# A change to a kernel

A Trainium2 kernel in raw Bass. Each change is traced through the code before it is run; then its result is given, and at the end why.

## The kernel

This version passes the check below. Parts that the changes do not touch are left out, as marked.

~~~python
from contextlib import ExitStack
import concourse.bass as bass
from concourse import mybir
F32 = mybir.dt.float32
F32R = mybir.dt.float32r
BF16 = mybir.dt.bfloat16
I32 = mybir.dt.int32
ALU = mybir.AluOpType
ACT = mybir.ActivationFunctionType
AX = mybir.AxisListType
P = 128
B, N, E = 8, 512, 256
TPB = N // P
NT = B * TPB
EC = E // P
D0 = 64
NX = 8
TOP0, TOP1 = 2, 1
INTER = 352
SI = 704
HID = 1024
NBLK0 = NT * TOP0 + NX - 1
NBLK1 = NT * TOP1 + NX - 1
H, DH = 16, 16
G = 4
SLOT = 64
EPS = 1e-5
MASKED = -3.0e38
class Lane:
    def __init__(self, sem):
        self.sem, self.count, self.todo, self.seen = sem, 0, [], {}
    def wait(self, *marks):
        for sem, value in marks:
            if self.seen.get(sem.name, 0) < value:
                self.seen[sem.name] = value
                self.todo.append(lambda e, sem=sem, value=value: e.wait_ge(sem, value))
    def do(self, emit):
        self.todo.append(emit)
    def mark(self, emit):
        self.count += 1
        self.todo.append(lambda e: emit(e).then_inc(self.sem, 1))
        return (self.sem, self.count)
    def dma(self, channel, emit):
        channel[1] += 16
        self.todo.append(lambda e: emit(e).then_inc(channel[0], 16))
        return (channel[0], channel[1])
class Ring:
    def __init__(self, slots, readers=None):
        self.slots, self.readers, self.at = slots, {} if readers is None else readers, 0
        self.taken = set()
    def take(self, lane):
        slot = self.slots[self.at % len(self.slots)]
        self.at += 1
        assert slot not in self.taken, slot
        self.taken.add(slot)
        for part in slot if isinstance(slot, tuple) else (slot,):
            lane.wait(*self.readers.get(part, ()))
        return slot
    def give(self, slot, *marks):
        self.taken.remove(slot)
        for part in slot if isinstance(slot, tuple) else (slot,):
            self.readers[part] = marks
def pipeline(n, steps):
    for t in range(n + len(steps) - 1):
        for k in reversed(range(len(steps))):
            if 0 <= t - k < n:
                steps[k](t - k)
def build(nc, a, out):
    ctx = ExitStack()
    with ctx:
        def sb(name, shape, dt=F32):
            return ctx.enter_context(nc.sbuf_tensor(name, shape, dt))
        def sem(name):
            return ctx.enter_context(nc.semaphore(name))
        def channel(name):
            return [sem(name), 0]
        X = sb("X", [P, NT, E])
        ARENA = 32768
        arena_at = nc.sbuf_base
        arena = sb("arena", [P, ARENA])
        def over(name, word, shape, dt):
            return nc.alloc_sbuf_tensor_at(name, shape, dt, offset=arena_at + 4 * word)
# ... lines 83 to 88 left out
        before = sb("before", [P, P])
# ... lines 90 to 115 left out
        normed = [nc.dram_tensor(f"normed{l}", [NT * P, E], F32, kind="Internal").ap() for l in range(2)]
        resid = nc.dram_tensor("resid", [NT * P, E], F32, kind="Internal").ap()
        results = nc.dram_tensor("results", [NBLK0 * P, E], F32, kind="Internal").ap()
        psum = ctx.enter_context(nc.psum_tensor("psum", [P, 8, 512], F32))
        bank_readers = {}
        def banks(slots):
            return Ring(slots, bank_readers)
# ... lines 123 to 135 left out
        def carve(t, at, *shape):
            n = 1
            for s in shape:
                n *= s
            v = t[:, at:at + n]
            names = "abcd"[:len(shape)]
            if len(shape) > 1:
                v = v.rearrange(f"p ({' '.join(names)}) -> p {' '.join(names)}",
                                **{k: s for k, s in zip(names, shape)})
            return v
        wu0 = carve(arena, 0, NX, EC, 2 * INTER)
        DC = 3
        IC = [P, P, INTER - 2 * P]
        wd0 = carve(arena, 11264, NX, DC, E)
        sgu = carve(arena, 17408, EC, 2, SI)
        SC = [P] * 5 + [SI - 5 * P]
# ... lines 152 to 217 left out
        def norm_stats(b):
            for t in range(b * TPB, (b + 1) * TPB):
                tile_stats(t)
            norm_scale(b)
        def tile_stats(t):
            dve.wait(k_resid[t])
            k_stats[t] = dve.mark(lambda e: e.bn_stats(stats[:, t % (2 * TPB), :], X[:, t, :]))
        def norm_scale(b):
            ts = range(b * TPB, (b + 1) * TPB)
            dve.wait(k_stats[ts[-1]])
            for t in ts:
                m = dve.mark(lambda e, t=t: e.bn_aggr(mv[:, t, :], stats[:, t % (2 * TPB), :]))
            dve.wait(m)
            s = slice(b * TPB, (b + 1) * TPB)
            m = dve.mark(lambda e: e.tensor_scalar(veps[:, s], mv[:, s, 1], EPS, None, ALU.add))
            pool.wait(m)
            k_rstd[b] = pool.mark(lambda e: e.tensor_tensor(rstd[:, s], veps[:, s], minus_half[:, s], ALU.pow))
        def norm_apply(t, dst):
            dve.wait(k_rstd[t // TPB])
            return dve.mark(lambda e: e.tensor_scalar(dst, X[:, t, :], mv[:, t, 0:1], rstd[:, t:t + 1],
                                                      ALU.subtract, ALU.mult))
# ... lines 239 to 241 left out
        def norm_batch(b, ring):
            s = ring.take(dve)
            for t in range(TPB):
                m = norm_apply(b * TPB + t, xn[:, s, t, :])
            return s, m
        def keep_normed(l, b, s, k):
            sp.wait(k)
            return sp.dma(c_norm_out[s], lambda e: e.dma_start(
                normed[l].rearrange("(b t p) c -> p b t c", p=P, t=TPB)[:, b, :, :], xn[:, s, :, :]))
# ... lines 251 to 277 left out
        def a_norm(b):
            st[b]["xn"] = norm_batch(b, xn_ring)
        def a_turn(b):
            s, k = st[b]["xn"]
            xs = xnT_ring.take(act)
            dve.wait(*xnT_ring.readers.get(xs, ()))
            st[b]["xnT"] = xs, transpose_batch(s, k, xnT[:, xs, :, :], tr_banks, xn_ring)
# ... lines 285 to 324 left out
        def a_fold(b):
            s, k = st[b]["en"]
            pe.wait(k)
            bk = a_banks.take(pe)
            m = pe.mark(lambda e: e.matmul(psum[0:D0, bk, 0:E], en_sb[0:D0, s, :], w_o, start=True, stop=True))
            en_readers.give(s, m)
            q = ew_readers.take(act)
            act.wait(m)
            k = act.mark(lambda e: e.activation(ew_sb[0:D0, q, :], psum[0:D0, bk, 0:E], ACT.Copy, scale=scale))
            a_banks.give(bk, k)
            st[b]["ew"] = q, k
# ... lines 336 to 370 left out
        def m_norm(b):
            s, k = norm_batch(b, xn_ring)
            st[b]["xn2"] = s, k, keep_normed(0, b, s, k)
        def m_turn(b):
            s, k, kept = st[b]["xn2"]
            st[b]["kept"] = kept
            st[b]["xnT_all"] = transpose_batch(s, k, xnT_all[:, b, :, :], tr_banks, xn_ring, kept)
        def m_gate(b):
            st[b]["gate"] = gate(0, b, xnT_all[:, b, :, :], st[b]["xnT_all"], a_banks)[1]
# ... lines 380 to 387 left out
            def step(emit):
                m = dve.mark(emit)
                dve.wait(m)
                return m
# ... lines 392 to 500 left out
        def invert(l, ring, at, kept):
            top, nblk = (TOP0, TOP1)[l], (NBLK0, NBLK1)[l]
            CH = 4
# ... lines 504 to 569 left out
        NC = len(SC)
# ... lines 571 to 614 left out
        def run(todo):
            for step in sorted(todo):
                for _, f, args in sorted(todo[step], key=lambda x: x[0]):
                    f(*args)
        def at(todo, step, rank, f, *args):
            todo.setdefault(step, []).append((rank, f, args))
        def load_attention_weights():
            sp.wait(*[m for marks in qT_readers.readers.values() for m in marks])
            sp.dma(c_wc, lambda e: e.dma_start(w_qkv, a["wqkvT"].rearrange("(c p) n -> p c n", p=P)))
            found["wc"] = sp.dma(c_wc, lambda e: e.dma_start(w_p, a["wpT"].rearrange("(c p) n -> p c n", p=P)))
        def find_rows(l, k_gate, ring, at_route, at_invert, kept):
            yield from route(l, k_gate, ring, at_route)
            yield from invert(l, ring, at_invert, kept)
        finder = []
        def find_some(n):
            if not finder:
                finder.append(find_rows(0, st[B - 1]["gate"], a_banks, 2048, 0, [st[b]["kept"] for b in (B - 2, B - 1)]))
            for _ in range(n):
                next(finder[0], None)
        ab = {}
        A_STEPS = [norm_stats, a_norm, a_turn, a_qkv, a_energy, a_fold, a_out, norm_stats, m_norm, m_turn, m_gate]
        PACE, LEAD = 3, 11
# ... lines 637 to 650 left out
        def load_rows(l, b, ring, xs, k_all):
            s = ring.take(pool)
            pool.wait(*k_all)
            return s, pool.dma(c_rows[s], lambda e: e.indirect_dma_start(
                out=xs[:, s, :], out_offset=None, in_=normed[l],
                in_offset=bass.IndirectOffsetOnAxis(ap=token_of[:, l, b:b + 1], axis=0)))
        def turn_rows(s, k, xs, xsT, bring, tring, ring):
            pe.wait(k)
            bk = bring.take(pe)
            for c in range(EC):
                emit = lambda e, c=c: e.transpose(psum[:, bk, c * P:(c + 1) * P], xs[:, s, c * P:(c + 1) * P], ident[:, :])
                m = pe.mark(emit) if c else pe.do(emit)
            ring.give(s, m)
            q = tring.take(act)
            act.wait(m)
            k = act.mark(lambda e: e.activation(xsT[:, q, :], psum[:, bk, 0:E], ACT.Copy))
            bring.give(bk, k)
            return q, k
        def keep_result(b, bk, m, y, y_ring, bring):
            s = y_ring.take(dve)
            dve.wait(m)
            k = dve.mark(lambda e: e.tensor_copy(y[:, s, :], psum[:, bk, 0:E]))
            bring.give(bk, k)
            sp.wait(k)
            k = sp.dma(c_res[s], lambda e: e.dma_start(results[b * P:(b + 1) * P, :], y[:, s, :]))
            y_ring.give(s, k)
            return k
# ... lines 678 to 688 left out
            def load(b):
                if b < 3:
                    pool.wait(k_resid[NT - 1])
                it[b]["xs"] = load_rows(0, b, rx, xs, all_normed)
            def turn(b):
                if b == 0:
                    act.wait(k_resid[NT - 1])
                it[b]["xsT"] = turn_rows(*it[b]["xs"], xs, xsT, t_banks, rt, rx)
# ... lines 697 to 700 left out
                def emit_up(e):
                    x = e.value_load(blk_expert[0:1, 0, b:b + 1], min_val=0, max_val=NX - 1)
                    for u in range(2):
                        for c in range(EC):
                            m = e.matmul(psum[:, pair[u], 0:INTER], xsT[:, q, c * P:(c + 1) * P],
                                         wu0[:, bass.ds(x, 1), c, u * INTER:(u + 1) * INTER],
                                         start=(c == 0), stop=(c == EC - 1))
                    return m
# ... lines 709 to 736 left out
                def emit_down(e):
                    x = e.value_load(blk_expert[0:1, 0, b:b + 1], min_val=0, max_val=NX - 1)
                    for c in range(DC):
                        m = e.matmul(psum[:, bk, 0:E], aT[0:IC[c], q, c * P:(c + 1) * P],
                                     wd0[0:IC[c], bass.ds(x, 1), c, :], start=(c == 0), stop=(c == DC - 1))
                    return m
# ... lines 743 to 749 left out
        def fetch(t, j):
            s = got_ring.take(pool)
            pool.wait(*k_res0)
            k = pool.dma(c_gath[s], lambda e: e.indirect_dma_start(
                out=c_got[:, s, :], out_offset=None, in_=results,
                in_offset=bass.IndirectOffsetOnAxis(ap=slot_of[:, j, t:t + 1], axis=0)))
            got[t, j] = s, k
        def add_fetched(t, j):
            s, k = got[t, j]
            dve.wait(k, k_resid[t])
            k = dve.mark(lambda e: e.scalar_tensor_tensor(
                X[:, t, :], c_got[:, s, :], top_w[:, j, t:t + 1], X[:, t, :], ALU.mult, ALU.add))
            got_ring.give(s, k)
            k_resid[t] = k
        got, got_ring = {}, Ring([0, 1])
        ROWS_S, ROWS_T = 3 * DH, 3 * DH + 2
        NG = H // G
# ... lines 767 to 779 left out
        O_BANK = banks([7])
# ... lines 781 to 785 left out
        def window(i):
            return max(i - 1, 0) * P, min(i + 2, TPB) * P
# ... lines 788 to 798 left out
        def c_norm(b, *tiles):
            if tiles[0] == 0:
                ct[b]["xn_slot"] = xn_ring.take(dve)
            s = ct[b]["xn_slot"]
            for t in tiles:
                k = norm_apply(b * TPB + t, xn[:, s, t, :])
            ct[b]["xn"] = s, k
        def c_turn(b):
            s, k = ct[b]["xn"]
            pool.wait(k, k_bias)
            t0 = b * TPB
            kb = pool.mark(lambda e: e.tensor_tensor(
                X[:, t0:t0 + TPB, :], X[:, t0:t0 + TPB, :],
                b_p[:, :].rearrange("p (o c) -> p o c", o=1).broadcast_to([P, TPB, E]), ALU.add))
            for t in range(TPB):
                k_resid[t0 + t] = kb
            xs = xnT_ring.take(act)
            dve.wait(*xnT_ring.readers.get(xs, ()))
            ct[b]["xnT"] = xs, transpose_batch(s, k, xnT[:, xs, :, :], s_banks, xn_ring)
# ... lines 818 to 853 left out
        def c_low(b, t):
            s, q_in, k_in, qv, kv, ka = ct[b]["hi", t]
            dve.wait(ka)
            dve.do(lambda e: e.tensor_tensor(qv[:, :, 1, :], q_in, qv[:, :, 0, :].bitcast(F32), ALU.subtract))
            kd = dve.mark(lambda e: e.tensor_tensor(kv[:, :, 2, :], k_in, kv[:, :, 0, :].bitcast(F32), ALU.subtract))
            qkv_ring.give(s, ka, kd)
            ct[b]["rows"] = ka, kd
        def rows_to_cols(src, p, dst, lane):
            bk = s_banks.take(pe)
            for t in range(TPB):
                emit = lambda e, t=t: e.transpose(psum[:, bk, t * P:(t + 1) * P], src(t).bitcast(F32), ident[:, :])
                m = pe.mark(emit) if t == TPB - 1 else pe.do(emit)
            lane.wait(m)
            if lane is act:
                k = act.mark(lambda e: e.activation(dst[:, p, :], psum[:, bk, :], ACT.Copy))
            else:
                k = dve.mark(lambda e: e.tensor_copy(dst[:, p, :], psum[:, bk, :]))
            s_banks.give(bk, k)
            return m, k
        def u_cols(u, of, i):
            b, g = divmod(u, NG)
            p = 2 * g + i
            qs = ct[b]["q"]
            pe.wait(*ct[b]["rows"])
            lane = act if of == "k" else dve
            lane.wait(*cols_readers.get(g, ()))
            if of == "k":
                m, k = rows_to_cols(lambda t: k_rows[:, t, p * P:(p + 1) * P], p, kT, lane)
                if p == H // 2 - 1:
                    k_ring.give(ct[b]["k"], m)
            else:
                m, k = rows_to_cols(lambda t: q_rows[:, qs, t, p * P:(p + 1) * P], p, qT, lane)
            un[u].setdefault("cols", []).append(k)
        cols_readers = {}
        def u_scores(u, i, hd):
            b, g = divmod(u, NG)
            lo, hi = window(i)
            w, off = hi - lo, i * P - lo
            pe.wait(*un[u]["cols"])
            p, r = 2 * g + hd // 2, SLOT * (hd % 2)
            bk = s_banks.take(pe)
            m = pe.mark(lambda e: e.matmul(
                psum[:, bk, 0:w], qT[r:r + ROWS_S, p, i * P:(i + 1) * P], kT[r:r + ROWS_S, p, lo:hi],
                start=True, stop=True))
            js = masked_ring.take(dve)
            dve.wait(m)
            k = dve.mark(lambda e: e.tensor_tensor_reduce(
                masked[:, js, 0:w], psum[:, bk, 0:w], mask[:, P - off:P - off + w], 1.0, MASKED,
                ALU.add, ALU.max, mx[:, b % 2, i, G * g + hd:G * g + hd + 1]))
            masked_ring.give(js, k)
            s_banks.give(bk, k)
            un[u]["mx"] = k
        def u_maxima(u):
            b, g = divmod(u, NG)
            qs = ct[b]["q"]
            m_in = mx[:, b % 2, :, G * g:G * g + G]
            rows_of = q_rowsv[:, qs, :, G * g:G * g + G, :]
            dve.wait(un[u]["mx"])
            k = dve.mark(lambda e: e.tensor_scalar(rows_of[:, :, :, ROWS_S], m_in, -1.0, None, ALU.mult))
            dve.wait(k)
            k = dve.mark(lambda e: e.scalar_tensor_tensor(
                rows_of[:, :, :, ROWS_S + 1], m_in, -1.0, rows_of[:, :, :, ROWS_S].bitcast(F32), ALU.mult, ALU.subtract))
            un[u]["maxima"] = k
        def u_cols_again(u, i):
            b, g = divmod(u, NG)
            p = 2 * g + i
            qs = ct[b]["q"]
            pe.wait(un[u]["maxima"])
            m, k = rows_to_cols(lambda t: q_rows[:, qs, t, p * P:(p + 1) * P], p, qT, act)
            if p == H // 2 - 1:
                q_ring.give(qs, m)
            un[u].setdefault("cols2", []).append(k)
        def u_exp(u, j, hd):
            b, g = divmod(u, NG)
            lo, hi = window(j)
            w = hi - lo
            if hd == 0:
                un[u]["pT", j] = pT_ring.take(act)
            s = un[u]["pT", j]
            pe.wait(*un[u]["cols2"])
            p, r = 2 * g + hd // 2, SLOT * (hd % 2)
            bk = s_banks.take(pe)
            m = pe.mark(lambda e: e.matmul(
                psum[:, bk, 0:w], kT[r:r + ROWS_T, p, j * P:(j + 1) * P], qT[r:r + ROWS_T, p, lo:hi],
                start=True, stop=True))
            act.wait(m)
            k = act.mark(lambda e: e.activation(
                pT[:, s, hd, 0:w], psum[:, bk, 0:w], ACT.Exp, scale=1.0 / E ** 0.5))
            s_banks.give(bk, k)
            if hd < G - 1:
                return
            if j == TPB - 1:
                cols_readers[g] = (m,)
            pool.wait(k)
            if j > 0:
                k = pool.mark(lambda e: e.affine_select(
                    out=pT[:, s, :, 0:P], in_=pT[:, s, :, 0:P], compare_op=ALU.is_ge, fill=0.0, base=0,
                    pattern=[[0, G], [1, P]], channel_multiplier=-1))
            if j < TPB - 1:
                k = pool.mark(lambda e: e.affine_select(
                    out=pT[:, s, :, w - P:w], in_=pT[:, s, :, w - P:w], compare_op=ALU.is_ge, fill=0.0, base=0,
                    pattern=[[0, G], [-1, P]], channel_multiplier=1))
            un[u]["pT", j] = s, k
        def u_values(u, j):
            b, g = divmod(u, NG)
            lo, hi = window(j)
            s, k = un[u]["pT", j]
            vs = ct[b]["v"]
            if j == 0:
                un[u]["o"] = O_BANK.take(pe)
            bk = un[u]["o"]
            pe.wait(k, ct[b]["k_v"])
            for hh in range(G):
                emit = lambda e, hh=hh: e.matmul(
                    psum[32 * hh:32 * hh + 32, bk, lo:hi], v32[:, vs, j, G * g + hh, :], pT[:, s, hh, 0:hi - lo],
                    start=(j == 0), stop=(j == TPB - 1), skip_group_check=True)
                m = pe.mark(emit) if hh == G - 1 else pe.do(emit)
            pT_ring.give(s, m)
            if j == TPB - 1:
                if g == NG - 1:
                    v_ring.give(vs, m)
                oT_ring.take(act)
                act.wait(m)
                k = act.mark(lambda e: e.activation(oT, psum[:, bk, :], ACT.Copy))
                O_BANK.give(bk, k)
                un[u]["oT"] = k
        def u_out(u):
            b, g = divmod(u, NG)
            pe.wait(un[u]["oT"])
            bk = s_banks.take(pe)
            for t in range(TPB):
                emit = lambda e, t=t: e.transpose(psum[:, bk, t * P:(t + 1) * P], oT[:, t * P:(t + 1) * P], ident[:, :])
                m = pe.mark(emit) if t == TPB - 1 else pe.do(emit)
            oT_ring.give(0, m)
            if g == 0:
                o_ring.take(dve)
            v = psum[:, bk, :].rearrange("p (t h f) -> p t h f", t=TPB, h=G)
            rec_ring.take(dve)
            dve.wait(m)
            k = dve.mark(lambda e: e.reciprocal(rec, v[:, :, :, DH]))
            dve.wait(k)
            k = dve.mark(lambda e: e.tensor_tensor(
                o[:, :, G * DH * g:G * DH * (g + 1)].rearrange("p t (h d) -> p t h d", h=G), v[:, :, :, 0:DH],
                rec.rearrange("p t (h i) -> p t h i", i=1).broadcast_to([P, TPB, G, DH]), ALU.mult))
            s_banks.give(bk, k)
            rec_ring.give(0, k)
            ct[b]["o"] = k
        def c_project(b, c):
            pe.wait(ct[b]["o"])
            if c == 0:
                oT2_ring.take(act)
            bk = s_banks.take(pe)
            for t in range(TPB):
                emit = lambda e, t=t: e.transpose(
                    psum[:, bk, t * P:(t + 1) * P], o[:, t, c * P:(c + 1) * P], ident[:, :])
                m = pe.mark(emit) if t == TPB - 1 else pe.do(emit)
            act.wait(m)
            k = act.mark(lambda e: e.activation(oT2[:, c, :], psum[:, bk, :], ACT.Copy))
            s_banks.give(bk, k)
            if c == EC - 1:
                o_ring.give(0, m)
            ct[b]["oT2"] = k
        def c_residual(b, half):
            pe.wait(ct[b]["oT2"])
            bk = s_banks.take(pe)
            for t in (2 * half, 2 * half + 1):
                for c in range(EC):
                    emit = lambda e, t=t, c=c: e.matmul(
                        psum[:, bk, (t % 2) * E:(t % 2 + 1) * E], oT2[:, c, t * P:(t + 1) * P], w_p[:, c, :],
                        start=(c == 0), stop=(c == EC - 1))
                    m = pe.mark(emit) if t % 2 and c else pe.do(emit)
            t0 = b * TPB + 2 * half
            dve.wait(m, k_resid[t0])
            k = dve.mark(lambda e: e.tensor_tensor(
                X[:, t0:t0 + 2, :].rearrange("p t c -> p (t c)"), X[:, t0:t0 + 2, :].rearrange("p t c -> p (t c)"),
                psum[:, bk, :], ALU.add))
            s_banks.give(bk, k)
            k_resid[t0] = k_resid[t0 + 1] = k
            if half == 0:
                return
            oT2_ring.give(0, m)
            ct[b]["projected"] = (m,)
            sp.wait(k)
            ct[b]["stored"] = sp.dma(c_resid, lambda e: e.dma_start(
                resid.rearrange("(b t p) c -> p b t c", p=P, t=TPB)[:, b, :, :], X[:, b * TPB:(b + 1) * TPB, :]))
        def d_norm(b, *tiles):
            c_norm(b, *tiles)
            if tiles[-1] == TPB - 1:
                s, k = ct[b]["xn"]
                ct[b]["xn4"] = s, k, keep_normed(1, b, s, k)
        def d_turn(b):
            s, k, ct[b]["kept"] = ct[b]["xn4"]
            xs = xnT_ring.take(act)
            dve.wait(*xnT_ring.readers.get(xs, ()))
            ct[b]["xnT4"] = xs, transpose_batch(s, k, xnT[:, xs, :, :], s_banks, xn_ring, ct[b]["kept"])
        def d_gate(b):
            xs, ks = ct[b]["xnT4"]
            m, ct[b]["gate"] = gate(1, b, xnT[:, xs, :, :], ks, s_banks)
            xnT_ring.give(xs, m)
        k_w = {}
        def load_expert(x):
            sp.wait(*arena_free(x))
            sp.dma(c_w1[x], lambda e: e.dma_start(w1[:, x, :, :], a["w1"][x].rearrange("(c p) n -> p c n", p=P)))
            k_w[x] = sp.dma(c_w1[x], lambda e: e.dma_start(w2[:, x, :, :], a["w2"][x].rearrange("(c p) n -> p c n", p=P)))
        def arena_free(x):
            if x < 2:
                return q_ring.readers[x]
            if x == 2:
                return k_ring.readers[0]
            if x in (3, 4):
                return cols_readers[NG - 1]
            return v_ring.readers[0] + v_ring.readers[1] + (ct[B - 1]["projected"] if x == NX - 1 else ())
        NU = B * NG
        cc = {}
        LOW = -2
        R_COLS, R_EXP, R_VAL, R_AGAIN, D_AGAIN, R_OUT, R_PROJ, D_PROJ, R_QKV = 0.7, 0.5, 2.8, 1.9, 1, 2.7, 1.7, 1, 2.6
        PRE = 4 * NG
        for b in range(B):
            s0 = (b - 1) * PRE - 1
            for i in range(TPB * TOP0):
                t, j = b * TPB + i // TOP0, i % TOP0
                at(cc, s0 - 1 + i, 9, fetch, t, j)
                at(cc, s0 + i, 8, add_fetched, t, j)
                if j == TOP0 - 1:
                    at(cc, s0 + i, 8.5, tile_stats, t)
            at(cc, s0 + 7, 9, norm_scale, b)
            at(cc, s0 + 8, 7, c_norm, b, 0, 1)
            at(cc, s0 + 9, 7, c_norm, b, 2, 3)
            at(cc, s0 + 10, 1.6, c_turn, b)
            for t in range(TPB):
                at(cc, s0 + 11 + t, R_QKV, c_qkv, b, t)
                at(cc, s0 + 12 + t, LOW, c_low, b, t)
        for u in range(NU):
            b, g = divmod(u, NG)
            for n, (of, i) in enumerate((("k", 0), ("k", 1), ("q", 0), ("q", 1))):
                at(cc, 4 * u - 2, n + R_COLS, u_cols, u, of, i)
            for i in range(TPB):
                for hd in range(G):
                    at(cc, 4 * u + i, hd, u_scores, u, i, hd)
                    at(cc, 4 * (u + 1) + i + 1, hd + R_EXP, u_exp, u, i, hd)
                at(cc, 4 * (u + 1) + i + 3, R_VAL, u_values, u, i)
            at(cc, 4 * (u + 1), -1, u_maxima, u)
            for i in range(2):
                at(cc, 4 * (u + 1), R_AGAIN + i * D_AGAIN, u_cols_again, u, i)
            at(cc, 4 * (u + 1) + 7, R_OUT, u_out, u)
            if g == NG - 1:
                s1 = 4 * (u + 1) + 8
                for c in range(EC):
                    at(cc, s1, R_PROJ + D_PROJ * c, c_project, b, c)
                for half in range(TPB // 2):
                    at(cc, s1 + 1, R_PROJ + D_PROJ * half, c_residual, b, half)
                for t in range(TPB):
                    at(cc, s1 + 1 + t // 2, 8, tile_stats, b * TPB + t)
                at(cc, s1 + 2, 9, norm_scale, b)
                at(cc, s1 + 3, 7, d_norm, b, 0, 1)
                at(cc, s1 + 4, 7, d_norm, b, 2, 3)
                at(cc, s1 + 5, 1.6, d_turn, b)
                at(cc, s1 + 5, 9, d_gate, b)
        end = 4 * NU
        at(cc, end - 4, 10, load_expert, 2)
        at(cc, end - 12, 10, load_expert, (B - 2) % 2)
        at(cc, end + 1, 10, load_expert, (B - 1) % 2)
        for x in (3, 4):
            at(cc, end + 5, 10, load_expert, x)
        for x in (5, 6, 7):
            at(cc, end + 10, 10, load_expert, x)
        run(cc)
        for _ in find_rows(1, ct[B - 1]["gate"], s_banks, 4096, 0, [ct[b]["kept"] for b in (B - 2, B - 1)]):
            pass
        k_expert1, k_token1 = found["expert", 1], found["token", 1]
        def experts1():
            h = carve(work, 0, 2, HID)
            hT = carve(work, 2048, 2, HID)
            xs = carve(work, 4096, 3, E)
            xsT = carve(work, 4864, 2, E)
            xr = carve(work, 5376, 4, E)
            y = carve(work, 6400, 3, E)
            rx, rt, rh, ra, rr, ry = (Ring(list(range(n))) for n in (3, 2, 2, 2, 4, 3))
            x_banks, u_banks, t_banks, o_banks = banks([6]), banks([(0, 1), (2, 3)]), banks([(4, 5)]), banks([7])
            it = [dict() for _ in range(NBLK1)]
            k_done = {}
            kept = [k_token1, k_expert1, ct[B - 1]["stored"]] + [ct[b]["kept"] for b in (B - 2, B - 1)]
            HC = HID // P
            def load(b):
                it[b]["xs"] = load_rows(1, b, rx, xs, kept)
            def load_residual(b):
                s = rr.take(pool)
                it[b]["xr"] = s, pool.dma(c_xrow[s], lambda e: e.indirect_dma_start(
                    out=xr[:, s, :], out_offset=None, in_=resid,
                    in_offset=bass.IndirectOffsetOnAxis(ap=token_of[:, 1, b:b + 1], axis=0)))
            def turn(b):
                it[b]["xsT"] = turn_rows(*it[b]["xs"], xs, xsT, x_banks, rt, rx)
            def up(b):
                q, k = it[b]["xsT"]
                pe.wait(k, k_w[min(b, NX - 1)], k_expert1)
                pair = u_banks.take(pe)
                def emit_up(e):
                    x = e.value_load(blk_expert[0:1, 1, b:b + 1], min_val=0, max_val=NX - 1)
                    for u in range(2):
                        for c in range(EC):
                            m = e.matmul(psum[:, pair[u], :], xsT[:, q, c * P:(c + 1) * P],
                                         w1[:, bass.ds(x, 1), c, u * N:(u + 1) * N],
                                         start=(c == 0), stop=(c == EC - 1))
                    return m
                m = pe.mark(emit_up)
                rt.give(q, m)
                s = rh.take(act)
                act.wait(m)
                k = act.mark(lambda e: e.activation(
                    h[:, s, :], psum[:, pair[0]:pair[0] + 2, :].rearrange("p a n -> p (a n)"), ACT.Gelu_apprx_tanh))
                u_banks.give(pair, k)
                it[b]["h"] = s, k
            def turn_h(b):
                s, k = it[b]["h"]
                pe.wait(k)
                pair = t_banks.take(pe)
                for c in range(HC):
                    emit = lambda e, c=c: e.transpose(psum[:, pair[c // 4], (c % 4) * P:(c % 4 + 1) * P],
                                                      h[:, s, c * P:(c + 1) * P], ident[:, :])
                    m = pe.mark(emit) if c % 4 == 3 else pe.do(emit)
                    if c == 3:
                        m0 = m
                rh.give(s, m)
                q = ra.take(dve)
                dve.wait(m0)
                kd = dve.mark(lambda e: e.tensor_copy(hT[:, q, 0:N], psum[:, pair[0], :]))
                dve.wait(m)
                kd = dve.mark(lambda e: e.tensor_copy(hT[:, q, N:2 * N], psum[:, pair[1], :]))
                t_banks.give(pair, kd)
                it[b]["hT"] = q, kd
            def down(b):
                q, k = it[b]["hT"]
                pe.wait(k)
                bk = o_banks.take(pe)
                def emit_down(e):
                    x = e.value_load(blk_expert[0:1, 1, b:b + 1], min_val=0, max_val=NX - 1)
                    for c in range(HC):
                        m = e.matmul(psum[:, bk, 0:E], hT[:, q, c * P:(c + 1) * P], w2[:, bass.ds(x, 1), c, :],
                                     start=(c == 0), stop=(c == HC - 1))
                    return m
                m = pe.mark(emit_down)
                ra.give(q, m)
                r, k = it[b]["xr"]
                s = ry.take(dve)
                dve.wait(m, k)
                k = dve.mark(lambda e: e.tensor_tensor(y[:, s, :], psum[:, bk, 0:E], xr[:, r, :], ALU.add))
                o_banks.give(bk, k)
                rr.give(r, k)
                pool.wait(k)
                k_done[s] = pool.dma(c_out[s], lambda e: e.indirect_dma_start(
                    out=out.rearrange("b n c -> (b n) c"),
                    out_offset=bass.IndirectOffsetOnAxis(ap=token_out[:, b:b + 1], axis=0),
                    in_=y[:, s, :], in_offset=None, bounds_check=NT * P - 1, oob_is_err=False))
                ry.give(s, k_done[s])
            pipeline(NBLK1, [load, lambda b: None, lambda b: (turn(b), load_residual(b)), up, turn_h, down])
            return list(k_done.values())
        sp.wait(*experts1())
        @block.tensor
        def _(e):
            for f in pe.todo:
                f(e)
        @block.scalar
        def _(e):
            for f in act.todo:
                f(e)
        @block.vector
        def _(e):
            for f in dve.todo:
                f(e)
        @block.gpsimd
        def _(e):
            for f in pool.todo:
                f(e)
        @block.sync
        def _(e):
            for f in sp.todo:
                f(e)
def kernel(**inputs):
    import numpy as np
    import concourse.bacc as bacc
    from concourse.bass_utils import run_bass_kernel_spmd
    g = {k: np.asarray(v) for k, v in inputs.items()}
    arrays = {
        "x": g["L0_attn_x"],
        "wkvT": np.concatenate([g["L0_attn_wk"], g["L0_attn_wv"]]).T,
        "wqT": g["L0_attn_wq"].T,
        "woT": g["L0_attn_wo"].T,
        "gate0T": g["L0_ffn_gate_w"].T,
        "wg": g["L0_ffn_wg"], "wu": g["L0_ffn_wu"], "wd": g["L0_ffn_wd"],
        "swg": g["L0_ffn_swg"], "swu": g["L0_ffn_swu"], "swd": g["L0_ffn_swd"],
        "wqkvT": np.concatenate([g["L1_attn_Wq"], g["L1_attn_Wk"], g["L1_attn_Wv"]]).T,
        "bqkv": np.concatenate([g["L1_attn_bq"], g["L1_attn_bk"], g["L1_attn_bv"]]),
        "wpT": g["L1_attn_Wp"].T, "bp": g["L1_attn_bp"],
        "w1": g["L1_ffn_W1"], "w2": g["L1_ffn_W2"], "gate1": g["L1_ffn_Wg"], "bg": g["L1_ffn_bg"],
    }
    arrays = {f"in_{k}": np.ascontiguousarray(v) for k, v in arrays.items()}
    nc = bacc.Bacc("TRN2", target_bir_lowering=False, num_devices=1)
    aps = {k[3:]: nc.dram_tensor(k, v.shape, mybir.dt.from_np(v.dtype), kind="ExternalInput").ap()
           for k, v in arrays.items()}
    out = nc.dram_tensor("out", arrays["in_x"].shape, F32, kind="ExternalOutput").ap()
    build(nc, aps, out)
    return run_bass_kernel_spmd(nc, [arrays], core_ids=[0]).results[0]["out"]
~~~

## The check

Each version is built for the chip and then run in the instruction-level simulator with its race detector on. The run must end, and the outputs must be finite and agree with the reference within bounds. A version can fail by a data race, a semaphore race, a deadlock, NaN or inf, wrong values, a read of memory that it has not written, or a refusal by the build. The simulator fills memory that was never written with NaN and refuses most reads of bytes that still belong to an earlier tile.

## Change 1, to the kernel above

~~~diff
--- before.py
+++ after.py
@@ -1065,8 +1065,8 @@
             return v_ring.readers[0] + v_ring.readers[1] + (ct[B - 1]["projected"] if x == NX - 1 else ())
         NU = B * NG
         cc = {}
-        LOW = -2
-        R_COLS, R_EXP, R_VAL, R_AGAIN, D_AGAIN, R_OUT, R_PROJ, D_PROJ, R_QKV = 0.7, 0.5, 2.8, 1.9, 1, 2.7, 1.7, 1, 2.6
+        LOW = 1.2
+        R_COLS, R_EXP, R_VAL, R_AGAIN, D_AGAIN, R_OUT, R_PROJ, D_PROJ, R_QKV = 0.7, 0.5, 1.8, 1.9, 1, 2.7, 1.7, 1, 3.6
         PRE = 4 * NG
         for b in range(B):
             s0 = (b - 1) * PRE - 1
~~~

### Trace

1. Hunk lines.
   - `LOW`: -2 to 1.2, the rank of `c_low(b, t)` at step `s0 + 12 + t`. It touches `qv`, `kv`, `qkv_ring` and `ct[b]["rows"]`.
   - `R_VAL`: 2.8 to 1.8, the rank of `u_values`. It touches `pT_ring`, `O_BANK` (bank 7), `v_ring` and `oT_ring`.
   - `R_QKV`: 2.6 to 3.6, the rank of `c_qkv(b, t)` at step `s0 + 11 + t`. It touches the q, k, v and qkv rings and `s_banks`.
   - No shape or new operand appears; only emission order moves, by `sorted(todo[step], key=lambda x: x[0])`.

2. `R_VAL` first. `u_values(u, j)` sits at step 4u+7+j and `u_exp(u, j, ·)` at 4u+5+j, two steps earlier, so `un[u]["pT", j]` is set. `pT_ring.take` runs at rank 0.5, before both 1.8 and 2.8, so takes and gives alternate as before. `O_BANK.take` at 4u+7 follows the give of unit u-1 at 4u+6. `oT_ring` is taken at 4u+10, and `u_out(u)` gives it at 4u+11, before the take at 4u+14. Nothing is lost.

3. `R_QKV`. Does a ring taken in `c_qkv` find its slot free? The body is left out. On the printed side, `c_low(b, t)` gives the `qkv_ring` slot at `s0+12+t` rank 1.2, before `c_qkv(b, t+1)` at the same step, rank 3.6. For k, `k_ring.give` happens in `u_cols(4b+3, "k", 1)` at step 16b+10, rank 1.7. The next batch's first `c_qkv` is at 16(b+1)-17+11 = 16b+10, rank 3.6, after it. The last value read of batch b-1 is at 16b+6, while batch b+1's first `c_qkv` is at 16b+10. The later rank suits every one of these gives.

4. `LOW`. With `s0 = (b - 1) * PRE - 1` = 16b-17, `c_low` runs at steps 16b-5, 16b-4, 16b-3 and 16b-2 for t = 0..3. The first unit of the batch is u = 4b, and its `u_cols` run at step 4u-2 = 16b-2, ranks 0.7 (k,0), 1.7 (k,1), 2.7 (q,0) and 3.7 (q,1). So at step 16b-2 the order is now `u_cols(4b, "k", 0)` and then `c_low(b, 3)`. With -2 the order was the other way.

5. What does the early `u_cols` wait for? `pe.wait(*ct[b]["rows"])` takes the tuple left by the last `c_low`, here tile 2: `ct[b]["rows"] = ka, kd`. The key exists, so the build does not stop. `rows_to_cols` then transposes `k_rows[:, t, p * P:(p + 1) * P]` for every t in `range(TPB)`, tile 3 included. Tile 3's low part is written only by `kd = dve.mark(... kv[:, :, 2, :] ...)` in `c_low(b, 3)`, queued afterwards. That `kv` is a view of `k_rows` tile t is set in the left-out `c_qkv`; the name `rows` and the wait in `u_cols` agree with it.

6. Does some other wait order the two? Take b = 1, step 14. `u_scores` of u = 3, i = 2, hd = 1 has rank 1, between 0.7 and 1.2. Its matmul follows the transposes on PE, where the Trainium skill's TensorE page says matmuls complete in program order, and `dve.wait(m)` holds DVE before `c_low`. The read is thus ordered before the write, and the transposes take tile 3's low part as an earlier batch left it. For b ≥ 1 the result is stale columns in `kT`.

7. Now b = 0, step -2. `u_scores` begins at step 0, so no score lies between. Fetches of batch 1 at that step have rank 9. On DVE, `c_low(0, 3)` waits only `ka`, the ACT mark of tile 3's rows. On PE the transposes wait tile 2's `ka, kd` and the bank readers in `s_banks.take`. The ACT lane's `act.wait(m)` on the transposes comes after that `ka`, so it does not hold DVE. PE's read of `k_rows` tile 3 and DVE's write of its low part therefore have no order either way. The four later transposes of p = 1 and the q columns come after rank 1.2 and use the right marks; only p = 0 of k is exposed.

8. Could an unwritten read come first? Whether those bytes were cleared or held arena data earlier lies in left-out lines, so that is not decided here.

9. Ranking. The first batch has an SBUF access pair with no ordering, met before the stale values of batch 1 could reach an output. The forecast is a data race between PE's transpose of `k_rows` tile 3 and DVE's low-part write; wrong values and an unwritten read are the lesser alternatives.

Verdict before the run: it fails with a data race (chance of passing: 3 in 100).

### Result

The version failed with a data race.

~~~text
RaceCondition: Single-core race (core 0)
WRITE(k_rows_50) without proper synchronization with prior op READ(k_rows_50) which is PE instruction #1674, but this WRITE is only synchronized with PE instructions through #1668.
Prior Instruction I-6577 :  PE Matmult out=[dt.float32@psum_set+1920:[[4096, 128], [1, 128]]] in=[dt.float32@ident_set:[[128, 128], [1, 128]], dt.float32@k_rows_50_set+3072:[[4096, 128], [1, 128]]] start_tensor_calc=True stop_tensor_calc=True is_transpose=True tile_size=(128, 128) tile_position=(0, 0)  update:S[s_pe]++1
Current Instruction I-16020 : ACT Activation out=[dt.float32r@k_rows_50_set+3072:[[4096, 128], [64, 16], [1, 32]]] in=[dt.float32@work_set+4864:[[8192, 128], [16, 16], [0, 2], [1, 16]], 0, 1, 0] func=ActivationFunctionType.Copy  update:S[s_act]++1
~~~

## Trying a fix

Steps 5 and 7 found the missing order: `LOW = 1.2` makes `u_cols` wait on tile 2's `rows`. PE #1674 reads `k_rows` tile 3 at +3072; the reported writer is likely `c_qkv`'s ACT Copy, synchronized through #1668, rather than DVE's low part. Publishing tile 3 first covers both.

~~~diff
--- before.py
+++ after.py
@@ -1066,5 +1066,5 @@
         NU = B * NG
         cc = {}
-        LOW = 1.2
+        LOW = 0.6
         R_COLS, R_EXP, R_VAL, R_AGAIN, D_AGAIN, R_OUT, R_PROJ, D_PROJ, R_QKV = 0.7, 0.5, 1.8, 1.9, 1, 2.7, 1.7, 1, 3.6
         PRE = 4 * NG
~~~

At step 16b-2, `c_low(b, 3)` at 0.6 now precedes `u_cols` at 0.7, so the wait names tile 3's ACT and DVE marks. `c_low` still runs later than at -2, and `c_qkv` at 3.6 still follows the previous tile's `qkv_ring` give and batch b-1's `k_ring` give at 1.7. The left-out `c_qkv` body and bank rotation leave a small risk, but waits still name earlier emitted marks. Chance of passing: 93 in 100.

The patched version passed the check.

The run confirms that with `LOW = 0.6` the reported pair is ordered and no second fault shows; the patched version was not run on a chip. The patch cures the fault: tile 3's marks are in `rows` before the first wait on them. It gives up the change's placing of `c_low` after `u_cols(4b, "k", 0)`, and keeps `R_VAL` and `R_QKV`. The margin is 0.1 of a rank. Naming `c_qkv` as the writer was a marked guess at left-out lines.

## Why change 1 failed

The rule comes from the code: `u_cols` orders its transposes of all four tiles behind one entry, `ct[b]["rows"]`, which `c_low(b, t)` overwrites once per tile, so the last overwrite has to be emitted first. The passing kernel was protected by `LOW = -2`.

A chip could be harmed too: the Trainium skill's architecture page calls unsynced concurrent access a real hazard, and `kT` could take old or half-written columns.

The trace in hindsight. The forecast was right. Steps 4 and 5 decided it, and both hold. The account is narrower than the message in one place: steps 7 and 9 name DVE's low-part write as the partner, while the reported writer is ACT's `Copy` into the same tile; both hang on the same missing wait. The batch is not printed. Step 6's stale low part for b ≥ 1 was not shown by a run, and the patched version lacks it, since its wait takes tile 3's marks. Step 6 orders only DVE's write after the read; it leaves out that in those batches, too, the wait does not name the ACT mark of tile 3's rows. Step 5 took `kv` as a view of `k_rows` from left-out `c_qkv`; the message's ACT write to `k_rows_50` supports the tile layout. Step 8's doubt about the failing version stays open.

To carry over. When a rank in a software schedule moves a step that overwrites a shared mark, or a step that waits on it, check that the last overwrite is still emitted before the first wait that has to stand for all of the writes. Then count every engine's write which that mark stood for, not only the moved one.
